# A change to a kernel

A Trainium2 kernel in raw Bass. Each change is traced through the code before it is run; then its result is given, and at the end why.

## The inputs

From the reference program:

~~~python
kernel_name = 'mk_decoder_preln_d1_seqx_r8_217c9c'
~~~

The reference program's inputs, by name, type and shape:

~~~text
x: float32 [64, 128, 128]
ctx_1024: float32 [64, 77, 128]
mask_BxSxS2_if1: int32 [64, 128, 77]
L0_attn_Wq: float32 [128, 128]
L0_attn_Wk: float32 [128, 128]
L0_attn_Wv: float32 [128, 128]
L0_attn_Wff: float32 [128, 128]
L0_attn_bff: float32 [128]
L0_xattn_Wq: float32 [128, 128]
L0_xattn_bq: float32 [128]
L0_xattn_Wk: float32 [128, 128]
L0_xattn_bk: float32 [128]
L0_xattn_Wv: float32 [128, 128]
L0_xattn_bv: float32 [128]
L0_xattn_Wo: float32 [128, 128]
L0_xattn_bo: float32 [128]
L0_ffn_Wp: float32 [128, 128]
L0_ffn_sim_matrix: float32 [8, 128]
L0_ffn_temperature: float32 []
L0_ffn_W1: float32 [8, 128, 512]
L0_ffn_b1: float32 [8, 512]
L0_ffn_W2: float32 [8, 512, 128]
L0_ffn_b2: float32 [8, 128]
~~~

## The kernel

This version passes the check below. Parts that the changes do not touch are left out, as marked.

~~~python
import concourse.bass as bass
from concourse import mybir
from contextlib import ExitStack
from math import exp, prod
F32 = mybir.dt.float32
F32R = mybir.dt.float32r
BF16 = mybir.dt.bfloat16
I32 = mybir.dt.int32
U32 = mybir.dt.uint32
ALU = mybir.AluOpType
ACT = mybir.ActivationFunctionType
AX = mybir.AxisListType
B, S, D = 64, 128, 128
SC = 77
H, DH = 16, 8
E, F = 8, 512
NS = 4
NB = B // NS
T = NS * S
TC = NS * SC
FC = F // 128
NPAIR = 6
KS = NPAIR * DH
NG = 2
HG = H // NG
GP = 64
KM = GP + KS + 3
CS = SC + KS
CR = CS + 3
# ... lines 30 to 35 left out
TS = 512
TQ = TS // 128
DW = D + 2
REGION = B * S + TS
NT = 2 * B * S // TS + E - 1
SPARE = E - 1
RP = B * S // 128
MC = 8
MW = RP // MC
FILLS = ((0, 2), (2, 5), (5, E))
X3_FROM = 18
SLOTS = E * REGION + SPARE * TS
ROUTE = 11
L2_EPS2 = 1e-24
UNITS = 4 * NS
LEAD = 1
STEPS = UNITS + LEAD + 2
BANK = {"q": 0, "k": 0, "cq": 1, "ck": 1, "m": 0, "cm": 0}
VW = 32
OW = VW // NG
NO = NS // 2
EARLY_BLOCKS = 11
EARLY = 15
BURSTS = {NB: (0, 2), NB + 1: (2, 4)}
# ... lines 60 to 67 stand in the diff
    def val(self, block, k=None):
        return block * self.per + (self.base + (self.per if k is None else k))
def program(nc, x, ctx_in, mask, Wq, Wk, Wv, Wff, bff, xWq, xbq, xWk, xbk, xWv, xbv, xWo, xbo,
            Wp, WpT, sim, temp, W12, out):
    ctx = ExitStack()
    with ctx:
        place_of = {}
        def sb(name, shape, dt=F32):
            tile = ctx.enter_context(nc.sbuf_tensor(name, shape, dt))
            place_of[name] = nc.sbuf_base - prod(shape[1:]) * (2 if dt == BF16 else 4)
            return tile
        def pb(name, shape):
            return ctx.enter_context(nc.psum_tensor(name, shape, F32))
        def sem(name, per=1):
            return Steps(ctx.enter_context(nc.semaphore(name)), per)
        def dram(name, shape, dt=F32):
            return nc.dram_tensor(name, shape, dt, kind="Internal").ap()
        x_v = x.rearrange("(n s) p d -> n p s d", s=NS)
        ctx_v = ctx_in.rearrange("(n s) p d -> n p s d", s=NS)
        mask_v = mask.rearrange("(n s) k p -> n k s p", s=NS)
        x3_d = dram("x3_d", [B * S, D])
        y12_d = dram("y12_d", [2 * B * S + TS, D])
        x3_v = x3_d.rearrange("(n s p) d -> n p s d", s=NS, p=S)
        stk = {n: [dram(f"stk_{n}{i}", [3, D, cols], BF16) for i in range(2)]
               for n, cols in (("q", T), ("k", T), ("cq", T), ("ck", TC))}
# ... lines 93 to 111 left out
        vaug, cvaug = ([big[:, k + i].rearrange("p (q g w) -> p q g w", g=NG, w=VW) for i in range(2)] for k in (0, 2))
        qkbig = sb("qkbig", [128, 4 * HG * T], BF16)
        cbig = sb("cbig", [128, 2 * H * (TC + T)], BF16)
        tab = sb("tab", [128, 2, NT], I32)
# ... lines 116 to 118 left out
        xin, xagain = sa("xin", [128, NS, D]), sa("xagain", [128, NS, D])
# ... lines 120 to 133 left out
        parts["ck"] = sa("parts_ck", [128, 3, TC], BF16)
        parts["m"] = parts["cm"] = sa("parts_m", [3 * H, T], BF16)
        place = {n: (2, 1, 0) if n in ("k", "ck") else (0, 1, 2) for n in parts}
        rest = {n: sa(f"rest_{n}", [128, T]) for n in ("q", "k")}
        rest["cq"] = rest["q"]
        rest["ck"] = sa("rest_ck", [128, TC])
        def stacks(tile, at, rows, heads, cols):
            return [tile[0:rows, at + i * heads * cols:at + (i + 1) * heads * cols].rearrange("p (h t) -> p h t", h=heads)
                    for i in range(2)]
        qs, ks = stacks(qkbig, 0, KM, HG, T), stacks(qkbig, 2 * HG * T, KM, HG, T)
        cks, cqs = stacks(cbig, 0, CR, H, TC), stacks(cbig, 2 * H * TC, CR, H, T)
# ... lines 145 to 148 left out
        oT = dict.fromkeys("sc", sa("oT", [128, NO, T]))
        rden = {n: sa(f"rden_{n}", [128, NS, H]) for n in ("s", "c")}
        on = dict.fromkeys("sc", sa("on", [128, NS, H, DH]))
        onT = dict.fromkeys("sc", sa("onT", [128, T]))
# ... lines 153 to 162 left out
        iota_r, iota_k, iota_t = sa("iota_r", [128, E]), sa("iota_k", [128, S * B // TS]), sa("iota_t", [128, NT])
# ... lines 164 to 175 left out
        xh, xl = ([over(f"{n}{i}", old) for i, old in enumerate(olds)] for n, olds in (("xh", ("xnT_1", "xin")), ("xl", ("xn_1", "rest_k"))))
        gl = [over(f"gl{c}", old) for c, old in enumerate(("parts_k", "xn_2", "xnT_2", "parts_cq"))]
        yT = over("yT", "parts_q", 0, F32)
        yo = [over(f"yo{i}", old, 0, F32, (128, TQ, D)) for i, old in enumerate(("xagain", "xres", "x2", "rest_q"))]
        xg = [sb(f"xg{i}", [128, TQ, DW]) for i in range(2)]
        number = [sb(f"number{i}", [128, TQ], I32) for i in range(2)]
        weight = [sb(f"weight{i}", [128, TQ]) for i in range(2)]
        row = [sb(f"row{i}", [128, TQ], I32) for i in range(NY)]
# ... lines 184 to 188 left out
        ident_ok = sem("ident_ok")
        preset = {n: sem(f"preset_{n}") for n in ("ck", "v", "cv")}
        ones_in = sem("ones_in", 32)
        gate_set, gate_mm, gate_ev = sem("gate_set"), sem("gate_mm"), sem("gate_ev")
        xa_in = sem("xa_in", 16)
        x_in, c_in, mk_in = sem("x_in", 16), sem("c_in", 16), sem("mk_in", 16)
# ... lines 195 to 199 left out
        ln_ok = {n: sem(f"ln{n}_ok", NS) for n in "123"}
        ONE = ("x1T", "x2T", "x3T", "cT", "q", "k", "v", "cq", "ck", "cv", "m", "cm", "onT_s", "onT_c",
# ... lines 202 to 207 left out
        part1 = {n: sem(f"{n}_part1") for n in ("q", "k", "cq", "ck")}
# ... lines 209 to 211 left out
        dumped = {n: sem(f"{n}_dumped", 16) for n in ("q", "k", "cq", "ck")}
        stacked = {n: sem(f"{n}_stacked", 16 * c) for n, c in
                   {"q": NG * len(RUNS), "k": NG * len(RUNS), "cq": NG * len(RUNS), "ck": NG * len(RUNS), "m": NG * 3, "cm": 3}.items()}
# ... lines 215 to 233 left out
        y_st = [sem(f"y_st{i}", 16 * TQ) for i in range(NY)]
# ... lines 235 to 237 left out
        h_f, gl_ok, w2_done = follow(st_f["s"], FC), follow(rden_ok["s"], FC), follow(pv_ok["s"], FC)
# ... lines 239 to 242 left out
        y12_in = [follow(s, 32) for s in [x_in, xa_in, c_in, mk_in] + [stacked[n] for n in ("q", "k", "cq", "ck")]]
# ... lines 244 to 250 left out
        empty = oT["c"][:].rearrange("p s q -> p (s q)")[:, 0:TQ * DW].rearrange("p (c w) -> p c w", c=TQ)
        widths = dict(cnt=E, full=E, tls=E, ends=E, used=E + 1, over=E, pre=E, rest_rows=E, base_i=E, first=1, cum=E * E,
                      more=E * (B * S // TS), past=NT * E, red=NT, iota2=NT, tab_f=2 * NT)
# ... lines 254 to 267 left out
        def gate_of(t):
            return LAST_GATE if t == NB + 1 else GATE
# ... lines 270 to 272 left out
            return ap.bitcast(F32)
        def in_pair(tile):
            return tile.rearrange("p q g w -> p q (g w)").rearrange("p q (a b) -> p q a b", b=OW)[:, :, 0:4:3, :]
        def on_(b):
            return not isinstance(b, int) or 0 <= b < NB
        def steps(engine, body, after={}):
            for t in range(-3, NB + 2):
                body(t, t % 2)
                if t in after:
                    after[t]()
        def wait_block(engine, s, b, k=None):
            if on_(b):
                engine.wait_ge(s.sem, s.val(b, k))
        def spare_tile(k):
            row = E * REGION + k * TS
            return xs_d[row:row + TS].rearrange("(p c) w -> p c w", c=TQ)
        with nc.Block() as block:
            @block.sync
            def _(sp):
                def constants():
                    for dst, src in CONSTS[::2]:
                        sp.dma_start(dst[:], src).then_inc(const_in.sem, 16)
# ... lines 295 to 310 stand in the diff
                            row, view = GP * g + DH * place, stk[n][b % 2][some].rearrange("c (i g j) t -> g (c i) j t", i=DH, g=NG)
# ... lines 312 to 320 stand in the diff
                        row, view = SC + DH * place, stk[n][b % 2][some].rearrange("c (i g j) t -> g (c i) j t", i=DH, g=NG)
                        for g in range(NG):
                            sp.dma_start(dst[row:row + DH * left, g * HG:(g + 1) * HG, :], view[g]).then_inc(stacked[n].sem, 16)
                def fold(b, dst):
                    sp.wait_ge(drained["m"].sem, drained["m"].val(b))
                    for g in range(NG):
                        for c in range(3):
                            row, head = GP * g + KS + c, H * c + HG * g
                            sp.dma_start(dst[row:row + 1, :, :], parts["m"][head:head + HG, :]).then_inc(stacked["m"].sem, 16)
                def body(t, par):
                    if on_(t - 1):
                        for n, dst in (("ck", cks), ("cq", cqs)):
                            wait_block(sp, st_f["c"], t - 3)
                            stack_cross(n, t - 1, dst[1 - par])
                    if on_(t):
                        wait_block(sp, mb_ok, t - 1)
                        sp.dma_start(mk[:], mask_v[t]).then_inc(mk_in.sem, 16)
# ... lines 338 to 343 stand in the diff
                    if on_(t):
# ... lines 345 to 351 stand in the diff
                        if t + 2 == 1:
                            sp.wait_ge(max_f["m"].sem, max_f["m"].val(0, 1))
                        for n, dst in (("q", qs), ("k", ks)):
                            wait_block(sp, st_f["s"], t)
                            stack(n, t + 2, dst[par])
                    if on_(t + 1):
                        if t + 1 >= 2:
                            fold(t + 1, qs[1 - par])
                        wait_block(sp, filled["cT"], t)
                        sp.dma_start(cin[:], ctx_v[t + 1]).then_inc(c_in.sem, 16)
                        wait_block(sp, xres_ok, t)
                        sp.dma_start(xagain[:], x_v[t + 1]).then_inc(xa_in.sem, 16)
                    if t == NB - 1:
                        load(0)
                        load(1)
                    if on_(t):
                        dump("cq", t)
                    if t in BURSTS:
                        for i in range(BURSTS[t][1], BURSTS[t][1] + 2):
                            load(i)
                def load(i):
                    par, j = of_tiles(i)
# ... lines 374 to 384 left out
                    sp.dma_start(xg[par][:], xs_d[bass.ds(start, TS)].rearrange("(p c) w -> p c w", c=TQ))\
                        .then_inc(xg_in[par].sem, 16)
                    if i + 1 < NT:
# ... lines 388 to 393 left out
                        sp.wait_ge(wl_ok.sem, wl_ok.val(i - NW))
                        sp.wait_ge(vl_ok.sem, vl_ok.val(i - NW))
                    e = sp.value_load(tab[0:1, 0, bass.ds(i, 1)], min_val=0, max_val=E - 1)
                    sp.dma_start(wraw[i % NW], W12[bass.ds(e, 1)].rearrange("e p w -> p (e w)")).then_inc(w_in[i % NW].sem, 16)
                def fills(lo, hi):
                    if lo == 0:
                        sp.wait_ge(fill_ok.sem, 3)
                        sp.wait_ge(base_seen.sem, 1)
                    for e in range(lo, hi):
                        end = sp.value_load(base_i[0:1, e:e + 1], min_val=0, max_val=E * REGION - TS)
                        sp.dma_start(xs_d[bass.ds(end, TS)].rearrange("(p c) w -> p c w", c=TQ), empty).then_inc(fill_st.sem, 16)
                def all_listed():
                    sp.wait_ge(fill_st.sem, 16 * (SPARE - 1 + E))
                    for b in (NB - 2, NB - 1):
                        sp.wait_ge(listed[b % 2].sem, listed[b % 2].val(b // 2))
                x3_all = x3_d.rearrange("(p c) d -> p c d", c=RP)
                def x3_piece(m):
                    c = slice(m * MW, (m + 1) * MW)
                    if m == 0:
                        sp.wait_ge(x3_st.sem, x3_st.val(NB - 1))
                    sp.dma_start(x3a[:, c, :], x3_all[:, c, :]).then_inc(x3_in.sem, 16)
                def spares(lo, hi):
# ... lines 416 to 422 stand in the diff
                        all_listed()
                    load(i)
                    if i == 8:
                        sp.wait_ge(drained["y_c"].sem, drained["y_c"].val(NB - 1))
                        sp.dma_start(x3_v[NB - 1], x3[:]).then_inc(x3_st.sem, 16)
                    if EARLY - len(FILLS) <= i < EARLY:
                        fills(*FILLS[i - EARLY])
                    if i >= X3_FROM and i % 2 == X3_FROM % 2 and (i - X3_FROM) // 2 < MC:
                        x3_piece((i - X3_FROM) // 2)
                for i in range(NT - NY, NT):
                    sp.wait_ge(y_st[i % NY].sem, y_st[i % NY].val(i // NY))
                y1_v = y12_d[0:B * S].rearrange("(p c) d -> p c d", c=RP)
                y2_v = y12_d[B * S:2 * B * S].rearrange("(p c) d -> p c d", c=RP)
                for m in range(MC):
                    c = slice(m * MW, (m + 1) * MW)
                    sp.dma_start(y1a[:, c, :], y1_v[:, c, :]).then_inc(y12_in[m].sem, 16)
                    sp.dma_start(y2a[:, c, :], y2_v[:, c, :]).then_inc(y12_in[m].sem, 16)
            @block.gpsimd
            def _(pool):
                fill = xrow[1][:, :, 0, :]
                nc.gpsimd.memset(ident[:], 0.0).then_inc(ident_ok.sem, 1)
                nc.gpsimd.memset(identb[:], 0.0).then_inc(ident_ok.sem, 1)
                nc.gpsimd.memset(ones[:], 1.0).then_inc(ident_ok.sem, 1)
                nc.gpsimd.memset(fill, 0.0).then_inc(ident_ok.sem, 1)
                nc.gpsimd.memset(mhalf[:], -0.5).then_inc(ident_ok.sem, 1)
                nc.gpsimd.memset(below[:], 1.0).then_inc(ident_ok.sem, 1)
                nc.gpsimd.memset(euler[:], exp(1.0)).then_inc(ident_ok.sem, 1)
                pool.wait_ge(ident_ok.sem, 7)
                for m in (ident, identb):
                    nc.gpsimd.affine_select(out=m[:], in_=m[:], compare_op=ALU.not_equal, fill=1.0, base=0,
                                            pattern=[[-1, 128]], channel_multiplier=1).then_inc(ident_ok.sem, 1)
                nc.gpsimd.affine_select(out=tri[:], in_=ones[:], compare_op=ALU.is_gt, fill=0.0, base=0,
                                        pattern=[[1, 128]], channel_multiplier=-1).then_inc(ident_ok.sem, 1)
                nc.gpsimd.affine_select(out=below[:], in_=below[:], compare_op=ALU.is_ge, fill=0.0, base=0,
                                        pattern=[[1, E], [-1, E]], channel_multiplier=0).then_inc(ident_ok.sem, 1)
                nc.gpsimd.iota(base[:], pattern=[[REGION, E]], base=0, channel_multiplier=0,
                               allow_small_or_imprecise_dtypes=True).then_inc(iotas.sem, 1)
                nc.gpsimd.iota(xrow[1][:, :, 0, D].bitcast(I32), pattern=[[1, TQ]], base=2 * B * S, channel_multiplier=TQ)\
                    .then_inc(fill_ok.sem, 1)
                pool.wait_ge(fill_ok.sem, 1)
                def power(n, b):
                    pool.wait_ge(ln_st[n].sem, ln_st[n].val(b))
                    wait_block(pool, ln_ok[n], b - 1)
# ... lines 466 to 488 left out
                def residual(dst, src, bias, done):
                    nc.gpsimd.tensor_tensor(out=dst[:], in0=src[:], in1=bias[:].unsqueeze(1).broadcast_to([128, NS, D]),
# ... lines 491 to 495 left out
                def twin(b, row):
                    pool.wait_ge(ln_ok["3"].sem, ln_ok["3"].val(b))
                    nc.gpsimd.tensor_copy(row[:, :, 1, 0:D], row[:, :, 0, 0:D]).then_inc(twin_ok.sem, 1)
                    nc.gpsimd.iota(row[:, :, :, D].bitcast(I32), pattern=[[S, NS], [B * S, 2]], base=b * T, channel_multiplier=1)\
# ... lines 500 to 504 left out
                def scatter(i, c):
                    if c == 0:
                        pool.wait_ge(yo_ok.sem, yo_ok.val(i))
                        pool.nop(nofuse=True)
                    nc.gpsimd.indirect_dma_start(out=y12_d, in_=yo[i % NY][:, c, :], in_offset=None,
                                                 bounds_check=2 * B * S - 1, oob_is_err=False,
                                                 out_offset=bass.IndirectOffsetOnAxis(ap=row[i % NY][:, c:c + 1], axis=0))\
                        .then_inc(y_st[i % NY].sem, 16)
                def result_rows(t):
                    for k in range(2 * TQ):
                        pool.wait_ge(st_f["c"].sem, st_f["c"].val(t - 2, 2 * k + 2))
                        scatter(BURSTS[t][0] + k // TQ, k % TQ)
                        if k == (2 if t == NB + 1 else 3):
                            norms(t - 3)
                def rows(b, lo, hi, tile):
                    pool.wait_ge(h_f.sem, h_f.val(tile, 1))
# ... lines 521 to 540 left out
                def body(t, par):
# ... lines 542 to 565 left out
                    if on_(t):
                        third("ck", t)
# ... lines 568 to 600 left out
                def places():
                    for tile in cks:
                        nc.gpsimd.tensor_copy(tile[0:SC].rearrange("p h (s k) -> p (h s) k", k=SC),
                                              identb[0:SC, 0:SC].unsqueeze(1).broadcast_to([SC, H * NS, SC]))\
                            .then_inc(preset["ck"].sem, 1)
                def numbers():
                    pool.wait_ge(const_in.sem, 16 * len(CONSTS))
                    pool.wait_ge(gate_set.sem, 4)
                    nc.gpsimd.tensor_tensor(out=sim_rn[:], in0=sim_ss[:], in1=mhalf[0:E, 0:1], op=ALU.pow)\
                        .then_inc(iotas.sem, 1)
                    nc.gpsimd.iota(iota_r[:], pattern=[[REGION, E]], base=0, channel_multiplier=0,
                                   allow_small_or_imprecise_dtypes=True).then_inc(iotas.sem, 1)
                    nc.gpsimd.iota(iota_k[:], pattern=[[TS, S * B // TS]], base=0, channel_multiplier=0,
                                   allow_small_or_imprecise_dtypes=True).then_inc(iotas.sem, 1)
                    nc.gpsimd.iota(iota_t[:], pattern=[[1, NT]], base=0, channel_multiplier=0,
                                   allow_small_or_imprecise_dtypes=True).then_inc(iotas.sem, 1)
                def first_spare():
                    pool.wait_ge(ident_ok.sem, 9)
                    places()
                    pool.dma_start(spare_tile(0), fill).then_inc(listed[1].sem, 16)
                def empty_tile():
                    pool.wait_ge(drained["oTT_c"].sem, drained["oTT_c"].val(NB - 1))
                    nc.gpsimd.memset(empty, 0.0).then_inc(fill_ok.sem, 1)
                    pool.wait_ge(fill_ok.sem, 2)
                    nc.gpsimd.iota(empty[:, :, D].bitcast(I32), pattern=[[1, TQ]], base=2 * B * S, channel_multiplier=TQ)\
                        .then_inc(fill_ok.sem, 1)
                steps(pool, body, {-2: numbers, -1: first_spare})
# ... lines 628 to 633 stand in the diff
                        rows(NB - 2, 0, 4, i)
                    if i == 5:
                        rows(NB - 2, 4, 6, i)
                        power("3", NB - 1)
                        rows(NB - 2, 6, 8, i)
                        empty_tile()
                    if i == 6:
                        twin(NB - 1, xrow[(NB - 1) % 2])
                    if i == 8:
                        odds(NB - 1)
                    if i in (10, 11):
                        rows(NB - 1, 4 * (i - 10), 4 * (i - 9), i)
# ... lines 646 to 657 stand in the diff
                    act.dma_start(dst[:], src).then_inc(const_in.sem, 16)
                def evac(dst, n, b, bank, cols=T, rows=128):
                    act.wait_ge(filled[n].sem, filled[n].val(b))
                    nc.scalar.activation(dst, wb[bank][0:rows, 0:cols], ACT.Copy).then_inc(drained[n].sem, 1)
                def first(n, b, bias=None):
                    p = parts[n]
                    act.wait_ge(filled[n].sem, filled[n].val(b))
                    src = wb[BANK[n]][0:p.shape[0], 0:p.shape[2]]
                    if bias is None:
                        i = nc.scalar.activation(p[:, place[n][0], :], src, ACT.Copy)
                    else:
                        i = nc.scalar.activation(p[:, place[n][0], :], src, ACT.Identity, bias=bias[:, 0:1])
                    i.then_inc(part1[n].sem, 1)
                def fold(b, dst):
                    act.wait_ge(drained["cm"].sem, drained["cm"].val(b))
                    for c in range(3):
                        act.dma_start(dst[CS + c:CS + c + 1, :, :], parts["cm"][H * c:H * (c + 1), :]).then_inc(stacked["cm"].sem, 16)
                def first_folds(b, dst):
                    act.wait_ge(drained["m"].sem, drained["m"].val(b))
                    for g in range(NG):
                        for c in range(3):
                            row, head = GP * g + KS + c, H * c + HG * g
                            act.dma_start(dst[row:row + 1, :, :], parts["m"][head:head + HG, :]).then_inc(stacked["m"].sem, 16)
# ... lines 681 to 683 left out
                def normalise(n, b, src, s):
# ... lines 685 to 687 left out
                    nc.scalar.activation(to, src[:, s, :], ACT.Identity, bias=lnnm[n][:, s:s + 1],
                                         scale=lnrs[n][:, s:s + 1]).then_inc(ln_ok[n].sem, 1)
# ... lines 690 to 706 left out
                def body(t, par):
                    def in_x(u):
                        if 2 <= u < 2 + NS and on_(t + 2):
                            normalise("1", t + 2, xin, u - 2)
                        if u == 4 and on_(t - 3):
                            evac(onT["c"][:], "onT_c", t - 3, 1)
                        if u == 5 and t >= NB and on_(t - 2):
                            evac(parts["cm"][:], "cm", t - 2, 0, rows=3 * H)
                        if u == (5 if t < NB else 7) and on_(t - 1):
                            if t == 1:
                                act.wait_ge(preset["cv"].sem, 4)
                            act.wait_ge(filled["cv"].sem, filled["cv"].val(t - 1))
                            nc.scalar.activation(in_pair(cvaug[1 - par])[0:SC, :, :, 0:DH],
                                                 wb[0][0:SC, :].rearrange("p (q g i) -> p q g i", g=NG, i=DH),
                                                 ACT.Copy).then_inc(drained["cv"].sem, 1)
                        if u == 7 and t < NB and on_(t - 2):
                            evac(parts["cm"][:], "cm", t - 2, 0, rows=3 * H)
                        if u == (8 if t < NB else 6) and on_(t - 2):
                            fold(t - 2, cqs[par])
                        if u == 8 and on_(t + 2):
                            evac(xnT["1"][:], "x1T", t + 2, 0)
                        if u == 9 and on_(t):
                            evac(cT[:], "cT", t, 1, TC)
                        if u == 10 and t == -2:
                            act.wait_ge(const_in.sem, 16 * len(CONSTS))
                        if u == 10 and on_(t + 2):
                            first("q", t + 2)
                        if u == 11 and on_(t):
                            wait_block(act, dumped["ck"], t - 1)
                            first("ck", t, bk_c)
                        if u == 12 and on_(t + 2):
                            second("q", t + 2)
                        if u == 13 and on_(t + 2):
                            first("k", t + 2)
                        if u == 13 and on_(t):
                            second("ck", t)
                    def in_y(u):
                        if 0 <= u < 0 + NS and on_(t - 3) and t <= NB:
                            norm3(t - 3, u)
                        if u == 4 and on_(t):
                            evac(onT["s"][:], "onT_s", t, 1)
                        if u == gate_of(t)["turned"] and on_(t - 3):
                            turned(t - 3)
                        if u == 7 and on_(t + 1):
                            evac(parts["m"][:], "m", t + 1, 0, rows=3 * H)
                        if u == 8 and on_(t + 1) and t + 1 < 2:
                            first_folds(t + 1, qs[1 - par])
                        if u in gate_of(t)["squares"] and on_(t - 3):
                            squares(t - 3, gate_of(t)["squares"].index(u))
                        if 10 <= u < 10 + NS and on_(t):
                            normalise("2", t, x2, u - 10)
                        if u == 13 and on_(t + 2):
                            if t + 2 == 0:
                                act.wait_ge(preset["v"].sem, 4)
                            act.wait_ge(filled["v"].sem, filled["v"].val(t + 2))
                            nc.scalar.activation(in_pair(vaug[par])[:, :, :, 0:DH],
                                                 wb[0][:].rearrange("p (q g i) -> p q g i", g=NG, i=DH),
                                                 ACT.Copy).then_inc(drained["v"].sem, 1)
                        if u == gate_of(t)["odds"] and on_(t - 3):
                            odds(t - 3)
# ... lines 767 to 770 left out
                        if t in OPENED and u == OPENED[t][1] + 1:
                            high(OPENED[t][0])
                            if t == NB + 1:
                                split_w(LATE)
# ... lines 775 to 780 left out
                    if t in BURSTS or t + 1 in BURSTS:
                        if t <= NB:
                            split_w(OPENED[t][0])
                def turned(b):
                    evac(xnT["3"][:], "x3T", b, gate_bank(b))
                def squares(b, half):
# ... lines 787 to 796 left out
                def odds(b):
# ... lines 798 to 805 left out
                def split_w(i):
                    par = i % 2
                    act.wait_ge(w_in[i % NW].sem, w_in[i % NW].val(i // NW))
                    if i >= 2:
                        act.wait_ge(h_f.sem, h_f.val(i - 2))
                    act.nop(nofuse=True)
                    nc.scalar.activation(wh[par], wraw[i % NW][:, 0:F], ACT.Copy).then_inc(wh_ok.sem, 1)
                def high(i):
                    act.wait_ge(xT_f.sem, xT_f.val(i))
                    if i >= 2:
                        act.wait_ge(h_f.sem, h_f.val(i - 2))
# ... lines 817 to 822 left out
                def tile(i, before, behind, between=None):
                    act.wait_ge(bias_ok.sem, bias_ok.val(i))
                    for c in range(FC):
                        act.wait_ge(h_f.sem, h_f.val(i, c + 1))
# ... lines 827 to 851 left out
                steps(act, body, {-1: gate})
                def last_block(i, c):
# ... lines 854 to 859 left out
                    if (i, c) == (6, 1):
                        turned(b)
                    if i == 7 and c < 2:
                        squares(b, c)
                for i in range(LATE, NT):
                    tile(i, i - 1 if i > LATE else None, i + 1 if i + 1 < NT else None, last_block)
                add_b2(NT - 1)
                out_v = out.rearrange("(p c) d -> p c d", c=RP)
                for m in range(MC):
                    c = slice(m * MW, (m + 1) * MW)
# ... lines 870 to 873 left out
            def _(dve):
# ... lines 875 to 905 left out
                def maxima(n, b, cols, between):
                    for u in range(STEPS):
                        if on_(b) and u < UNITS:
                            s, half, g = u // 4, u // 2 % 2, u % 2
                            dve.wait_ge(max_f[n].sem, max_f[n].val(b, u + 1))
                            nc.vector.tensor_reduce(out=negm[n][:, s, HG * g + 4 * half:HG * g + 4 * half + 4],
# ... lines 912 to 915 left out
                def divide(n, b, k):
                    key, half = f"oTT_{n}", slice(2 * k, 2 * k + 2)
# ... lines 918 to 925 left out
                def add_residual(n, b, res, dst):
# ... lines 927 to 930 left out
                    nc.vector.tensor_tensor(out=dst[:], in0=wb[1][:].rearrange("p (s d) -> p s d", s=NS), in1=res[:],
                                            op=ALU.add).then_inc(drained[k].sem, 1)
                    dve.wait_ge(drained[k].sem, drained[k].val(b))
                def choose(b):
# ... lines 935 to 951 left out
                def mark(b):
# ... lines 953 to 962 left out
                def weigh(b):
# ... lines 964 to 966 left out
                    dve.wait_ge(ln_ok["3"].sem, ln_ok["3"].val(b))
# ... lines 968 to 973 left out
                def route(b):
# ... lines 975 to 991 left out
                def masks(b, dst, k):
# ... lines 993 to 997 left out
                    nc.vector.tensor_copy(dst[0:SC, k * n:(k + 1) * n, :], mbT[:].unsqueeze(1).broadcast_to([SC, n, T]))\
                        .then_inc(mask_ok.sem, 1)
                def body(t, par):
                    def in_x(u):
# ... lines 1002 to 1013 left out
                        if u == 12 and on_(t):
                            wait_block(dve, part3["ck"], t - 1)
                            remainder("ck", t, bk_c)
# ... lines 1017 to 1019 left out
                    def in_y(u):
# ... lines 1021 to 1027 left out
                        if u == 10 and on_(t + 3):
                            dve.wait_ge(x_in.sem, x_in.val(t + 3))
                            stats("1", t + 3, xin)
                        if u == gate_of(t)["choose"] and on_(t - 3):
                            choose(t - 3)
                        if u == gate_of(t)["mark"] and on_(t - 3):
                            mark(t - 3)
                        if u == gate_of(t)["weigh"] and on_(t - 3):
                            weigh(t - 3)
                        if u == gate_of(t)["route"] and on_(t - 3):
                            route(t - 3)
# ... lines 1039 to 1045 left out
                        if t in OPENED and u == OPENED[t][1] + 1:
                            low(OPENED[t][0])
                        if t == NB + 1 and u == 15:
                            split_both(LATE)
# ... lines 1050 to 1086 left out
                def split_both(i):
                    if i == 0:
                        dve.wait_ge(dumped["cq"].sem, dumped["cq"].val(NB - 1))
# ... lines 1090 to 1102 left out
                def result(i):
# ... lines 1104 to 1107 left out
                    nc.vector.tensor_copy(row[k][:], number[par][:]).then_inc(yo_ok.sem, 1)
                    dve.wait_ge(back_f.sem, back_f.val(i))
                    nc.vector.tensor_tensor(out=yo[k], in0=t_bank[:].rearrange("p (c d) -> p c d", c=TQ),
                                            in1=weight[par][:].unsqueeze(2).broadcast_to([128, TQ, D]),
# ... lines 1112 to 1139 left out
                count = [0]
                def step(i):
                    count[0] += 1
                    i.then_inc(table_step.sem, 1)
                def stepped():
                    dve.wait_ge(table_step.sem, count[0])
# ... lines 1146 to 1195 left out
                def late_iota():
                    step(nc.vector.tensor_scalar(iota2[:, 0:NT - EARLY], iota_t[:, 0:NT - EARLY], float(TS), first_row[:, 0:1],
# ... lines 1198 to 1201 left out
                def early_table(k):
                    if k < len(EARLY_OPS):
                        if k == 0:
                            dve.wait_ge(iotas.sem, 5)
                            dve.wait_ge(ident_ok.sem, 11)
# ... lines 1207 to 1227 left out
                steps(dve, body, {-3: beside_first, -2: gate, -1: beside_and_bias})
# ... lines 1229 to 1238 left out
                def late_rows():
                    step(nc.vector.tensor_tensor(out=tab_f[:, 1, EARLY:NT], in0=iota2[:, 0:NT - EARLY], in1=red[:, 0:NT - EARLY],
                                                 op=ALU.add))
                LATE_OPS = ([late_counts] + tiles_needed(tls, False) + [late_tiles] + add_up(full, ends) + [late_rest]
                            + layout(EARLY, NT - EARLY, rest_rows, late_rows))
                def last_block(i, c):
# ... lines 1245 to 1252 left out
                    if (i, c) == (7, 3):
                        choose(b)
                    if (i, c) == (8, 0):
                        mark(b)
                    if (i, c) == (8, 3):
                        weigh(b)
                    if (i, c) == (9, 1):
                        route(b)
# ... lines 1261 to 1267 left out
                for i in range(LATE, NT):
                    tile(i, i - 1 if i > LATE else None, i + 1 if i + 1 < NT else None, last_block)
                result(NT - 1)
                dve.wait_ge(x3_in.sem, x3_in.val(MC - 1))
                for m in range(MC):
                    c = slice(m * MW, (m + 1) * MW)
# ... lines 1274 to 1280 left out
            def _(pe):
                pe.wait_ge(ident_ok.sem, 11)
# ... lines 1283 to 1303 left out
                def operands(n, half, g, shift):
                    if n in ("m", "s"):
                        return slice(GP * g, GP * g + KS + 3 * shift), 4 * half
                    return slice(0, CR if shift else CS), HG * g + 4 * half
                def scores(n, b, u, qst, kst, cols):
# ... lines 1309 to 1326 left out
                def values(n, b, u, va, last):
# ... lines 1328 to 1332 left out
                    for c in range(4):
                        i = nc.tensor.matmul(pv[s // 2][VW * c:VW * (c + 1), slot * S:(slot + 1) * S],
                                             va[:, HG * s + 4 * half + c, g, :],
                                             probs[u % 4][:, c * S:(c + 1) * S], start=(g == 0), stop=(g == 1))
                    i.then_inc(pv_ok[n].sem, 1)
                def beside(attn, maxi, between):
                    for u in range(STEPS):
                        if maxi and u < UNITS:
                            scores(maxi[0], maxi[1], u, *maxi[2:])
# ... lines 1342 to 1372 left out
                def body(t, par):
                    def in_x(u):
# ... lines 1375 to 1386 left out
                        if u == 8 and on_(t + 2):
                            pe.wait_ge(ln_ok["1"].sem, ln_ok["1"].val(t + 2))
# ... lines 1389 to 1397 left out
                        if u == 11 and on_(t):
                            pe.wait_ge(drained["cT"].sem, drained["cT"].val(t))
                            product("ck", t, cw_k[:], cT[:], TC)
                        if u == 13 and on_(t + 2):
                            product("k", t + 2, w_k[:], xnT["1"][:], T)
                    def in_y(u):
# ... lines 1404 to 1407 left out
                        if u == gate_of(t)["turn"] and on_(t - 3):
# ... lines 1409 to 1413 left out
                        if u in gate_of(t)["scores"] and on_(t - 3):
                            gate_scores(t - 3, gate_of(t)["scores"].index(u))
                        if u == 12 and on_(t + 2):
                            by_token("v", t + 2, 0, xnT["1"], w_v[:], D, S)
                        if u == 14 and on_(t):
                            pe.wait_ge(ln_ok["2"].sem, ln_ok["2"].val(t))
                            transposes("x2T", t, 1, [xn["2"][:, s, :] for s in range(NS)], 128)
                        if u == gate_of(t)["count"] and on_(t - 3):
                            count_before(t - 3)
                        if u == 16 and on_(t):
                            pe.wait_ge(drained["x2T"].sem, drained["x2T"].val(t))
                            product("cq", t, cw_q[:], xnT["2"][:], T)
                        if t in OPENED and u == OPENED[t][1]:
                            front(OPENED[t][0])
                        if t == NB + 1 and u == 16:
                            outputs_T("c", NB - 1, 0)
                        if u == 2 and t in BURSTS:
                            back(BURSTS[t][1] - 1)
                    if t == -1:
                        for u in range(STEPS):
                            in_x(u)
                    attn = maxi = None
                    wait_block(pe, max_ok["cm"], t - 2)
                    if on_(t):
                        pe.wait_ge(drained["v"].sem, drained["v"].val(t))
                        pe.wait_ge(stacked["m"].sem, stacked["m"].val(t))
                        attn = ("s", t, qs[par], ks[par], vaug[par], S, ("c", t - 3))
# ... lines 1441 to 1448 stand in the diff
                        pe.wait_ge(max_ok["cm"].sem, max_ok["cm"].val(t - 2))
                        pe.wait_ge(exp_ok["c"].sem, exp_ok["c"].val(t - 3))
                        pe.wait_ge(oT_ok["c"].sem, oT_ok["c"].val(t - 3))
                        burst(*BURSTS[t])
                        pe.wait_ge(g_ok.sem, g_ok.val(BURSTS[t][1] - 1))
                    attn = maxi = None
                    wait_block(pe, max_ok["m"], t + 1)
                    if on_(t - 2):
                        pe.wait_ge(drained["cv"].sem, drained["cv"].val(t - 2))
                        pe.wait_ge(stacked["cm"].sem, stacked["cm"].val(t - 2))
                        attn = ("c", t - 2, cqs[par], cks[par], cvaug[par], SC, ("s", t))
# ... lines 1460 to 1467 stand in the diff
                    beside(attn, maxi, in_y)
                def gate():
                    pe.wait_ge(drained[user[0][0]].sem, user[0][1])
                    pe.wait_ge(gate_set.sem, 5)
                    nc.tensor.transpose(wb[0][:, 0:E], sim_u[:], ident[0:E, 0:E]).then_inc(gate_mm.sem, 1)
                    pe.wait_ge(gate_ev.sem, 1)
                    nc.tensor.matmul(wb[0][:, 0:E], wp_n[:], simT[:], start=True, stop=True).then_inc(gate_mm.sem, 1)
                    pe.wait_ge(gate_ev.sem, 2)
                    pe.wait_ge(gate_set.sem, 6)
                    nc.tensor.matmul(wb[0][:, 0:D], bv_x, cw_o[:], start=True, stop=True).then_inc(gate_mm.sem, 1)
                    pe.wait_ge(gate_set.sem, 7)
                def turn3(b):
                    pe.wait_ge(ln_ok["3"].sem, ln_ok["3"].val(b))
                    transposes("x3T", b, gate_bank(b), [xrow[b % 2][:, s, 0, 0:D] for s in range(NS)], 128)
                def gate_scores(b, half):
                    n = f"pj{half}"
                    pe.wait_ge(drained["x3T"].sem, drained["x3T"].val(b))
                    claim(half, n, b)
                    for k in range(2):
                        s = 2 * half + k
                        i = nc.tensor.matmul(wb[half][:, (D + E) * k:(D + E) * (k + 1)], xnT["3"][:, s * S:(s + 1) * S],
# ... lines 1489 to 1504 left out
                def front(i):
# ... lines 1506 to 1508 left out
                    for c in range(TQ):
                        last = nc.tensor.transpose(x_bank[:, c * 128:(c + 1) * 128], xg[par][:, c, 0:D], ident[:])
                    last.then_inc(xT_f.sem, 1)
                def back(i):
                    claim(1, "back", i)
                    pe.wait_ge(yT_ok.sem, yT_ok.val(i))
                    for c in range(TQ):
                        last = nc.tensor.transpose(t_bank[:, c * 128:(c + 1) * 128], yT[:, c * 128:(c + 1) * 128], ident[:])
                    last.then_inc(back_f.sem, 1)
                def up(i, c):
                    if i >= 1:
                        pe.wait_ge(g_ok.sem, g_ok.val(i - 1, 2 * c + 2))
                    w, par = slice(c * 128, (c + 1) * 128), i % 2
                    nc.tensor.matmul(h_banks[c], wh[par][:, w], xh[par], start=True, stop=False)
                    nc.tensor.matmul(h_banks[c], wh[par][:, w], xl[par], start=False, stop=False)
                    nc.tensor.matmul(h_banks[c], wl[par][:, w], xh[par], start=False, stop=True).then_inc(h_f.sem, 1)
                def down(i, c):
                    par, w = i % 2, slice(c * 128, (c + 1) * 128)
# ... lines 1527 to 1576 left out
                steps(pe, body, {-1: gate})
# ... lines 1578 to 1594 left out
                for i in range(LATE, NT):
                    tile(i, i - 1 if i > LATE else None, i + 1 if i + 1 < NT else None, last_block)
                last_half(NT - 1)
                back(NT - 1)
_OUT = ("out_dram", (B * S, D))
def kernel(x, ctx_1024, mask_BxSxS2_if1, L0_attn_Wq, L0_attn_Wk, L0_attn_Wv, L0_attn_Wff, L0_attn_bff, L0_xattn_Wq,
# ... lines 1601 to 1606 left out
    by_slot = np.array([(HG * g + 4 * u + c) * DH + i for u in range(2) for c in range(4) for g in range(2)
# ... lines 1608 to 1633 left out
~~~

## The check

Each version is built for the chip and then run in the instruction-level simulator with its race detector on. The run must end, and the outputs must be finite and agree with the reference within bounds. A version can fail by a data race, a semaphore race, a deadlock, NaN or inf, wrong values, a read of memory that it has not written, or a refusal by the build. The simulator fills memory that was never written with NaN and refuses most reads of bytes that still belong to an earlier tile. The race detector takes semaphore waits and drains, with what follows from them, as order. Queue order serves between TensorE's matmuls and transposes, except in the row-tile case below; on another engine it does not order a compute instruction's write after an earlier compute instruction's read, whatever the distance. It also counts as data races, when nothing orders them, two engines on one PSUM bank and 32-partition quadrant, reads included; two matmuls from different row tiles of one tiling mode into one bank and quadrant; and two Pool instructions in which different Q7 cores both read or both write the same 16 partitions, the cores being counted from each operand's start partition. A wait on an engine's compute instruction covers its earlier compute instructions. Most reads of SBUF or PSUM bytes last written under another tensor's name are refused, padding included.

## Change 1, to the kernel above

~~~diff
--- before.py
+++ after.py
@@ -60,8 +60,9 @@
 LATE = 4
 NY = 4
 GATE = dict(turn=4, turned=5, scores=(8, 9), squares=(8, 9), choose=12, mark=13, odds=14, count=15, weigh=15, route=16)
-LAST_GATE = dict(turn=0, turned=1, scores=(2, 5), squares=(3, 6), choose=9, mark=10, odds=11, count=11, weigh=12, route=12)
-OPENED = {NB - 1: (0, 17), NB: (2, 17), NB + 1: (4, 13)}
+LAST_GATE = dict(turn=0, turned=1, scores=(4, 6), squares=(5, 7), choose=10, mark=11, odds=12, count=13, weigh=13, route=14)
+FIVE = range(20, 28)
+OPENED = {NB - 1: (0, 17), NB: (2, 17), NB + 1: (4, 15)}
 class Steps:
     def __init__(self, sem, per, base=0):
         self.sem, self.per, self.base = sem, per, base
@@ -295,16 +296,20 @@
                 def dump(n, b):
                     sp.wait_ge(part3[n].sem, part3[n].val(b))
                     sp.dma_start(stk[n][b % 2].rearrange("c r t -> r c t"), parts[n][:]).then_inc(dumped[n].sem, 16)
-                def ones_under(n, dst, row, heads):
+                def first_loads():
+                    constants()
+                    sp.wait_ge(ident_ok.sem, 7)
+                    for g in range(NG):
+                        for i in range(2):
+                            ones_under(ks[i], GP * g + KS, slice(0, HG))
+                            ones_under(cks[i], CS, slice(g * HG, (g + 1) * HG))
+                def ones_under(dst, row, heads):
                     cols = dst.shape[2] // NS
                     sp.dma_start(dst[row:row + 3, heads, :].rearrange("c j (s k) -> c (j s) k", k=cols),
                                  ones[0:3, 0:cols].unsqueeze(1).broadcast_to([3, HG * NS, cols])).then_inc(ones_in.sem, 16)
                 def stack(n, b, dst):
                     sp.wait_ge(dumped[n].sem, dumped[n].val(b))
                     for g in range(NG):
-                        if n == "k" and b < 2:
-                            sp.wait_ge(ident_ok.sem, 7)
-                            ones_under(n, dst, GP * g + KS, slice(0, HG))
                         for place, skip in RUNS:
                             left = 3 - skip
                             some = slice(0, left) if n == "q" else slice(skip, 3)
@@ -312,9 +317,6 @@
                             sp.dma_start(dst[row:row + DH * left, :, :], view[g]).then_inc(stacked[n].sem, 16)
                 def stack_cross(n, b, dst):
                     sp.wait_ge(dumped[n].sem, dumped[n].val(b))
-                    if n == "ck" and b < 2:
-                        for g in range(NG):
-                            ones_under(n, dst, CS, slice(g * HG, (g + 1) * HG))
                     for place, skip in RUNS:
                         left = 3 - skip
                         some = slice(0, left) if n == "cq" else slice(skip, 3)
@@ -338,6 +340,9 @@
                     if on_(t - 3):
                         sp.wait_ge(drained["y_c"].sem, drained["y_c"].val(t - 3))
                         sp.dma_start(x3_v[t - 3], x3[:]).then_inc(x3_st.sem, 16)
+                    if t == -2:
+                        sp.wait_ge(ln_ok["1"].sem, ln_ok["1"].val(0))
+                        sp.dma_start(xin[:], x_v[1]).then_inc(x_in.sem, 16)
                     if on_(t + 2):
                         dump("q", t + 2)
                         dump("k", t + 2)
@@ -345,7 +350,7 @@
                         wait_block(sp, stacked["ck"], t - 1)
                         sp.nop(nofuse=True)
                         dump("ck", t)
-                    if on_(t + 3):
+                    if on_(t + 3) and t != -2:
                         wait_block(sp, ln_ok["1"], t + 2)
                         sp.dma_start(xin[:], x_v[t + 3]).then_inc(x_in.sem, 16)
                     if on_(t + 2):
@@ -416,7 +421,7 @@
                     sp.wait_ge(fill_ok.sem, 1)
                     for k in range(lo, hi):
                         sp.dma_start(spare_tile(k), xrow[1][:, :, 0, :]).then_inc(fill_st.sem, 16)
-                steps(sp, body, {-3: constants, 0: lambda: spares(1, 3), 1: lambda: spares(3, 5),
+                steps(sp, body, {-3: first_loads, 0: lambda: spares(1, 3), 1: lambda: spares(3, 5),
                                  2: lambda: spares(5, SPARE)})
                 for i in range(LATE + 2, NT):
                     if i == EARLY:
@@ -628,6 +633,7 @@
                 def odds(b):
                     pool.wait_ge(dv_ok.sem, dv_ok.val(b))
                     nc.gpsimd.tensor_tensor(out=ev[:], in0=euler[:], in1=dv[:], op=ALU.pow).then_inc(ev_ok.sem, 1)
+                written = TQ * LATE
                 for i in range(LATE, NT):
                     if i == 4:
                         twin(NB - 2, xrow[NB % 2])
@@ -646,12 +652,17 @@
                     elif i >= 6:
                         pool.wait_ge(h_f.sem, h_f.val(i, 1))
                         for c in range(TQ):
-                            scatter(i - 2 if i < 10 else i - 4, c)
+                            scatter(written // TQ, written % TQ)
+                            written += 1
                             if (i, c) == (7, 1):
                                 norms(NB - 1)
-                for i in range(NT - 4, NT):
-                    for c in range(TQ):
-                        scatter(i, c)
+                    if i in FIVE:
+                        pool.wait_ge(h_f.sem, h_f.val(i, 4))
+                        scatter(written // TQ, written % TQ)
+                        written += 1
+                while written < TQ * NT:
+                    scatter(written // TQ, written % TQ)
+                    written += 1
             @block.scalar
             def _(act):
                 for dst, src in CONSTS[1::2]:
@@ -1441,8 +1452,8 @@
                     if on_(t + 1):
                         for n in ("q", "k"):
                             pe.wait_ge(stacked[n].sem, stacked[n].val(t + 1))
-                        if isinstance(t, int) and t + 1 < 2:
-                            pe.wait_ge(ones_in.sem, ones_in.val(t + 1))
+                        if t + 1 == 0:
+                            pe.wait_ge(ones_in.sem, ones_in.val(3))
                         maxi = ("m", t + 1, qs[1 - par], ks[1 - par], S)
                     beside(attn, maxi, in_x if t != -1 else None)
                     if t in BURSTS:
@@ -1460,8 +1471,7 @@
                     if on_(t - 1):
                         for n in ("cq", "ck"):
                             pe.wait_ge(stacked[n].sem, stacked[n].val(t - 1))
-                        if isinstance(t, int) and t - 1 < 2:
-                            pe.wait_ge(ones_in.sem, ones_in.val(2 + t - 1))
+                        if t - 1 < 2:
                             pe.wait_ge(preset["ck"].sem, t)
                         pe.wait_ge(mask_ok.sem, mask_ok.val(t - 1))
                         maxi = ("cm", t - 1, cqs[1 - par], cks[1 - par], SC)
~~~

### Trace

1. Hunks in order.
 - Constants: `LAST_GATE` slots move, a new `FIVE = range(20, 28)`, and `OPENED[NB + 1]` goes from slot 13 to 15. This touches PSUM banks `wb[0]`, `wb[1]` and `x_bank` at t = NB+1 = 17.
 - SP: `first_loads` runs `constants()` and then eight `ones_under` DMAs into `ks[0..1]` and `cks[0..1]`, on `ones_in`.
 - `stack` and `stack_cross` lose their own `ones_under` calls, and `stack` loses its `ident_ok` wait.
 - SP body: at t = -2 the `x_v[1]` load moves ahead of `dump("q", 0)`, and the old site skips t = -2.
 - `steps` gets `first_loads` in place of `constants`.
 - Pool: scatters run from a counter `written`, with one extra per tile for i in `FIVE`; the tail is drained by a while loop.
 - PE: a single `ones_in.val(3)` wait at t+1 == 0; the later `ones_in` waits are removed.

2. Does the `ones_in` count agree? `ones_in = sem("ones_in", 32)`. The loops g in 0..1 and i in 0..1 issue two DMAs each, so 8 DMAs at 16 make 128. `val(3)` is 3*32 + 32 = 128. The wait is for the full total, so no partial mixture of increments can meet it, and the Trainium skill's DMA page makes the full count the proof of landing.

3. Do the eight DMAs cover what the removed ones wrote? Sizes: KS = 6*8 = 48, CS = 77+48 = 125, HG = 8, GP = 64, T = 512, TC = 308. For `ks[i]`, rows 48..50 and 112..114 are written over `slice(0, HG)` with cols = 512/4 = 128. For `cks[i]`, rows 125..127 are written for heads 0..7 and 8..15 with cols = 308/4 = 77. The source shape [3, 32, cols] fits both. These are the same rows, heads and parities as before (b = 0, 1).

4. Is the source ready? `ones` is the third memset; SP does `sp.wait_ge(ident_ok.sem, 7)`. Pool issues seven memsets and itself waits for 7 before its affine selects add to the semaphore, so 7 means all seven are done. Later Pool work only reads `ones`, in the `tri` select. Nothing SP does first is needed by those memsets, so the wait cannot stall for ever.

5. Can the earlier ones DMAs collide? `stack("k")` writes rows 64g..64g+47, beside rows 64g+48..50. `fold` and `first_folds` write row `GP * g + KS + c` of `qs`, a different column range of `qkbig`. `places()` writes `tile[0:SC]`, partitions 0..76 of `cks`, while the ones sit on 125..127. `stack_cross` writes from row 77 up to 124. All are disjoint. The ones rows in `cbig` now get written at t = -3 rather than at t = 1 and 2; printed lines show only `stacks` views on it there, and the remaining declarations are left out.

6. Who reads the ones, and behind which wait? First read is the "s" scores at t = 0, behind the wait at t = -1: `if t + 1 == 0: pe.wait_ge(ones_in.sem, ones_in.val(3))`. Every later "s" and "c" read by PE follows on the same engine after that wait. For the cross side, t = 1 and 2 keep `pe.wait_ge(preset["ck"].sem, t)`; `t - 1 < 2` equals the old test for integer t, and `steps` passes only integers. That side closes.

7. x load. At t = -3 SP loads `x_v[0]`. At t = -2 it waits `ln_ok["1"].val(0)` = 4 and loads `x_v[1]`. Question: overwrite of `xin` while still read, or a cycle? ACT's four `normalise("1", 0, xin, …)` calls run in `in_x` at u = 2..5 of t = -2, each incrementing `ln_ok`; they follow DVE `stats("1", 0)`, issued at t = -3. None needs a dump. `first("q", 0)` comes later at u = 10. So the wait resolves without SP's dumps, and the load is behind the readers. The old site has `and t != -2`, so block 1 is loaded once and t = -1 loads block 2 after `ln_ok` val(1). `x_in` still rises one load at a time.

8. Last gate, t = 17, b = 14. PE: turn 0, back(3) at 2, scores 4 and 6, count 13, front(4) 15, outputs_T 16. ACT: turned 1, squares 5 and 7, odds 12, high(4) and split_w(4) at 16. DVE: choose 10, mark 11, weigh 13, route 14, split_both(4) 15, low(4) 16. Each gate consumer's slot follows or equals its producer's. STEPS = 16+1+2 = 19, so u = 16 exists.

9. DVE's order is new: `split_both(LATE)` at 15 now precedes `low(4)` at 16; formerly low came at 14. Is there a cycle? split_both needs the ACT half, made by `split_w(LATE)` right after `high(4)`. high waits `xT_f` from PE's front at u = 15. Front can wait on the bank drain made by route, DVE slot 14, before 15. split_w's waits, `w_in` and `h_f.val(2)`, belong to a burst that precedes. So the chain is DVE ≤ 14, PE 15, ACT 16, DVE 15, DVE 16: acyclic. outputs_T at PE u = 16 comes after front, so it cannot hold front back. The bodies of `low` and `split_both` are partly left out.

10. Pool's norms at t = 17 come at k == 2, behind `st_f["c"]` count 6, then need squares at u = 7. Pool pauses there a little longer. PE's scores at 4 and 6 need `drained["x3T"]` from ACT slot 1, and half 1 claims bank 1 after back(3). That drain belongs to result(3) on DVE; its slot is left out, but result waits for no scatter of its own tile. choose at 10 follows norms. No loop back to Pool appears in the printed lines.

11. Scatter counter. LATE = 4, TQ = 4: `written` = 16, tile 4. The `elif i >= 6` follows `if i in (10, 11)`, so i = 6..9 scatter tiles 4..7 and i = 12 starts at 32, tile 8. This matches `i - 2` and `i - 4`. NT = 32 + 7 = 39. At i = 20, tile 16 goes out, then tile 17 c = 0 after `h_f.val(20, 4)`. At i = 27 it starts at 99, ends at 104: tiles through 25. At i = 38 it sends tile 36; the while loop sends 37 and 38. Every column goes out once.

12. Does running ahead block? The furthest is tile 25 at i = 27, and tile 26 at i = 28. `result(i - 1)` belongs to tile i (the trailing `result(NT - 1)` shows the lag), so result(26) happens in DVE's tile 27. Pool waits on `yo_ok`; DVE waits only on scatters four tiles older, which are issued sooner than before. A tile split over two iterations is safe, since its `yo_ok` wait at c == 0 stays earlier on Pool.

13. Semaphore check for `y_st[i % NY]`: scatter(i) follows `yo_ok(i)`, and its slot's previous scatters were awaited before `yo` was reused, so 64 per round cannot mix. The tail waits on SP still get 64 per tile.

14. Weighing: no fault was met in the printed lines. The riskiest access is the ones rows now written into `cks` and `ks` far before use, closed by `pe.wait_ge(ones_in.sem, ones_in.val(3))`. Second is DVE's swapped split_both and low, closed by front waiting on nothing past DVE slot 14. The remaining doubt lies in omitted bank claims and `cbig` aliases. The forecast is that the version passes.

Verdict before the run: it passes the check (chance of passing: 77 in 100).

### Result

The version failed with a data race.

~~~text
RaceCondition: Single-core race (core 0)
WRITE(parts_q) without proper synchronization with prior op READ(parts_q) that updates q_dumped to 16, but this WRITE only waited on q_dumped >= 0. The prior op is SDMA packets on HWDGE queue of SP (qSPDynamicHW) engines 0,1,2,3,4,5,6,7,8,9,10,11,12,13,14,15 (#19 on engine 0).
Prior Instruction I-104 :  SP DMACopy wait:S[q_part3]>=1 out=[dt.bfloat16@stk_q0_set:[[512, 128], [65536, 3], [1, 512]]] in=[dt.bfloat16@parts_q_set:[[1536, 128], [512, 3], [1, 512]]] queue=qSPDynamicHW mode=Copy oob_is_err=True cce_op=AluOpType.bypass single_packet=False ant_dge_precooked=True  update:S[q_dumped]+=16
Current Instruction I-4860 : ACT Activation wait:S[q_filled]>=2 out=[dt.bfloat16@parts_q_set:[[1536, 128], [1, 512]]] in=[dt.float32@wb0_set:[[512, 128], [1, 512]], 0, 1, 0] func=ActivationFunctionType.Copy  update:S[q_part1]++1
~~~

## Trying a fix

At t = -1, u = 10, ACT's `first("q", 1)` (I-4860) writes `parts_q` behind only `q_filled` >= 2, while SP's `dump("q", 0)` (I-104) may still be reading it. Before the change, `x_v[1]` was loaded after both block-0 dumps on SP's queue. Within a ring a later write follows an earlier read, so `x_in.val(1)`, through the normalising and the product, covered that read. The new `if t == -2:` load stands ahead of `dump("q", 0)`, and that order is gone. `dump("k", 0)` and `parts_k` lose it alike. A repair must wait for `dumped` of the previous block before each `first`, as `ck` does. Moving the load back would undo the aim.

~~~diff
--- before.py
+++ after.py
@@ -742,4 +742,5 @@
                             act.wait_ge(const_in.sem, 16 * len(CONSTS))
                         if u == 10 and on_(t + 2):
+                            wait_block(act, dumped["q"], t + 1)
                             first("q", t + 2)
                         if u == 11 and on_(t):
@@ -749,4 +750,5 @@
                             second("q", t + 2)
                         if u == 13 and on_(t + 2):
+                            wait_block(act, dumped["k"], t + 1)
                             first("k", t + 2)
                         if u == 13 and on_(t):
~~~

The full count of 16 for block 0 proves both `parts` reads over before ACT overwrites them, and `part3` of that block comes with it, likely covering `rest_q` and `rest_k` too. No cycle is expected: the dumps stand in SP's body one step earlier, and from block 2 on the x load already followed them. `wait_block` skips block -1. The remaining risk is a second order lost with the early load, or a fault of the last gate or the scatters in left-out lines. Chance of passing: 77 in 100.

The patched version passed the check.

The run confirms that the two waits remove the race; the patched version was not run on a chip. They cure it and keep the early load. "before each `first`" is too wide: from t = 0 PE's `stacked` wait already orders it, so the waits matter only at t = -1. The k wait was not tested alone, and the remarks on `rest_q` and `rest_k` guess at left-out lines.

## Why change 1 failed

The deciding rule is that, within one ring, a later packet's write comes after an earlier packet's read. The Trainium skill's DMA page gives it, and 128 partitions put both transfers on all 16 engines. At t = -1 this was the sole cover, since PE runs `in_x(u)` before waiting on `stacked[n]`; from t = 0 that wait comes first. A chip could be harmed: stacked q could mix blocks; not run.

The trace in hindsight. Step 7 went wrong. It asked only whether `xin` is overwritten too early or a cycle forms, and "None needs a dump" served as proof that the wait resolves. It did not ask what the old position of the load protected.

Printed code showed the gap: `first` waits only on `filled[n]`, whereas for "ck" the body has `wait_block(act, dumped["ck"], t - 1)` before it.

Step 14 therefore named the wrong riskiest access: the ones rows are ordered, and the patched version passed with them and with the scatter counts of step 11 unchanged.

To carry over. When a DMA is moved ahead of others on its queue, list the earlier transfers whose source reads its completion used to cover, and find for each rewrite of those sources another wait, with the first loop trips, where the pipeline order differs, checked separately.
